# Mean-aggregating graph layer with batch norm, ReLU, residual and layer norm

A Trainium2 kernel in raw Bass, and a series of changes to it. Each change is traced through the code, then its result is given.

The tensor engine multiplies groups of 640 rows by combined weights split into high and low parts, and the rows go through `h_out` to `h_dram`. In a loop of turns, each pair u fills 256 destination slots, gathers rows of `x`, forms differences, multiplies them by the left weights and adds the scaled result `zz` to `h_dram` with an accumulating scatter issued by `add_z` on Pool. `load_sums` then reads each group back, and `take_sums`, `square` and `take_squares` collect column sums for the batch norm. A second phase scales, shifts, applies the ReLU, adds `x` and normalises each row. Semaphores order all of it: DMAs add 16 on completion, compute instructions add 1, and several double buffers count on one semaphore per parity.

## The inputs

The reference program's inputs, by name, type and shape:

~~~text
x: float32 [50000, 512]
src: int32 [75000]
dst: int32 [75000]
L0_gnn_W_l: float32 [512, 512]
L0_gnn_b_l: float32 [512]
L0_gnn_W_r: float32 [512, 512]
L0_gnn_gamma: float32 [512]
L0_gnn_beta: float32 [512]
~~~

## The kernel

This version passes the check below. Parts that the changes do not touch are left out, as marked.

~~~python
from contextlib import ExitStack
import concourse.bass as bass
from concourse import mybir
ALU = mybir.AluOpType
ACT = mybir.ActivationFunctionType
AX = mybir.AxisListType
F32 = mybir.dt.float32
F32R = mybir.dt.float32r
BF16 = mybir.dt.bfloat16
I32 = mybir.dt.int32
U32 = mybir.dt.uint32
P = 128
TG = 5
GR = TG * P
PW = 2 * P
WIN = 10
HW = (6, 7)
HOTS = sum(HW)
H1 = WIN - HW[1]
FRONT = 8
EARLY = 2
BEHIND = 1
REACH = 3
LAG = 3
EMPTY = 1 << 16
EPS = 1e-5
NB2 = 9
def largest_divisor(n, most):
    return max(k for k in range(1, most + 1) if n % k == 0)
def kernel_body(
    nc, x, xT_whole, xT_part, src, dst, wT_l, b_l, wT_r, gamma, beta, out
):
    N, D = x.shape
    E = src.shape[0]
    KC = D // P
    G = N // GR
    LAST = N - G * GR
    U = G
    TILES = -(-N // P)
    LAST_ROWS = N - (TILES - 1) * P
    EB = largest_divisor(E, P)
    NB = E // EB
    BP = largest_divisor(NB, P)
    BC = NB // BP
    HALF = WIN // 2 * U
    assert D == KC * P and KC * P == 512 and 0 < LAST <= P and N + 2 * P < EMPTY and HALF <= 512
    assert G % 2 == 0 and (G - FRONT) % 2 == 0 and WIN * EB >= PW and G > FRONT + 8 and NB2 < G - 2
    CW = D + 8
    sum_dram = nc.dram_tensor("sum_scratch", (N, CW), F32).ap()
    mean_dram = nc.dram_tensor("mean_scratch", (N, D), F32).ap()
    h_dram = nc.dram_tensor("h_scratch", (N + 2 * P, D), F32).ap()
    def rows_in(g):
        return LAST if isinstance(g, int) and g == G else P
    def tiles_in(g):
        return 1 if isinstance(g, int) and g == G else TG
    def group_of(t, g):
        if isinstance(g, int) and g == G:
            return t[G * GR:N, :]
        return t[bass.ds(g * GR, GR), :].rearrange("(p t) f -> p t f", t=TG)
    def part_of(tile, g):
        return tile[0:LAST, 0, :] if isinstance(g, int) and g == G else tile
    def stored(g):
        return 8 * (g - g % 2) + 16
    with ExitStack() as ctx:
        def sem(name):
            return ctx.enter_context(nc.semaphore(name))
        def allocator(stack, side="left"):
            return lambda name, shape, dt: stack.enter_context(nc.sbuf_tensor(name, shape, dt, side=side))
        def ps(name):
            return ctx.enter_context(nc.psum_tensor(name, [P, 512], F32))
# ... lines 71 to 146 left out
        dT_hi = [sr(f"dT_hi{h}", [P, KC, P], F32R) for h in range(2)]
        dT_lo = [sr(f"dT_lo{h}", [P, KC, P], F32R) for h in range(2)]
        general = ExitStack()
        sg = allocator(general, "right")
# ... lines 151 to 159 left out
        repeated = sg("repeated", [P, 1], F32)
        e_write = sg("e_write", [P, 1], U32)
        e_x = sg("e_x", [P, CW], F32)
        e_sum = sg("e_sum", [P, CW], F32)
        e_count = sg("e_count", [P, 1], F32)
        general.close()
        xn = sr("xn", [P, 2, D], F32)
        xf = sr("xf", [P, 2, 2, D], F32)
        xe = sr("xe", [P, D], F32)
        xe_hi = sr("xe_hi", [P, D], F32R)
        xe_lo = sr("xe_lo", [P, D], F32R)
        dd = sr("dd", [P, 2, D], F32)
        zz = sr("zz", [P, 2, D], F32)
        spread = sr("spread", [P, PW], F32R)
        hot = sr("hot", [P, HOTS, P], BF16)
        hotx = sr("hotx", [P, WIN, P], BF16)
        right.close()
        one.close()
        s2 = allocator(ctx)
        EARLY2, KEPT = 2, 6
        hx = s2("hx", [P, NB2, 2, TG, D], F32)
        places = (0, 1, 3, 4, 5, 6, 2, 7, 8)
        hb = [hx[:, i, 0] for i in places]
        xb = [hx[:, i, 1] for i in places]
        bn = [hb[NB2 - 1][:, i, :] for i in range(5)]
# ... lines 185 to 190 left out
        pd = [ps("pd0"), ps("pd1")]
        pe_, px, pz, psl, p6, p7 = (ps(n) for n in ("pe", "px", "pz", "psl", "p6", "p7"))
        banks = [(pe_, px), (pz, psl), (p6, p7)]
        spread_to, turned = (pe_, p6), (px, p7)
        turn = [pe_, px, pz, psl, *pd]
        inverse = [p7[:, 8 * r:8 * r + 8] for r in range(4)]
        s_wl_in, s_wr_in, s_src, s_dst, s_vec = (sem(n) for n in (
# ... lines 198 to 212 left out
        s_hot, s_slot, s_ct, s_idx, s_wgt = (sem(n) for n in (
            "one_hots_built", "slots_filled", "slots_copied", "indices_ready", "weights_ready"))
        s_is = sem("index_steps")
        s_gn = [sem(f"rows_gathered{h}") for h in range(2)]
        s_gf = [sem(f"neighbours_gathered{h}") for h in range(2)]
        s_ge = sem("extras_gathered")
        s_go = sem("gather_allowed")
        s_t, s_xeh, s_xel, s_spread = (sem(n) for n in (
            "differences_begun", "extras_hi", "extras_lo", "spread_ready"))
        s_e, s_d, s_x, s_dh, s_dl, s_z, s_ze = (sem(n) for n in (
            "extras_spread", "differences_ready", "differences_transposed", "dT_hi_ready", "dT_lo_ready",
            "z_summed", "z_copied"))
        s_sc = [sem(f"z_added{h}") for h in range(2)]
        s_sl = [sem(f"h_loaded{b}") for b in range(2)]
        s_sl_end = [sem(f"h_end_loaded{i}") for i in range(3)]
        s_a1, s_sq, s_a2 = sem("sums_taken"), sem("squares_ready"), sem("squares_taken")
        s_fz, s_fzd = sem("dump_cleared"), sem("dump_set")
        s_zero, s_zf, s_blk, s_sle, s_eq, s_er, s_sg, s_ss, s_sp, s_sa, s_scg = (sem(n) for n in (
            "zeros_ready", "general_sums_cleared", "block_free", "edges_loaded", "same_row_steps", "repeats_found",
            "sources_gathered", "sums_gathered", "block_summed", "sums_added", "sums_scattered"))
        s_ml, s_mc, s_mm, s_ms, s_mnext = (sem(n) for n in (
            "sums_loaded", "mean_steps", "means_ready", "means_stored", "means_written"))
        s_c = [sem(f"general_{n}") for n in ("loaded", "difference", "transposed", "hi", "lo", "product", "added",
                                             "stored", "squared", "taken")]
        s_done, s_bs, s_b1, s_b2, s_bnr = (sem(n) for n in (
            "phase_one_done", "columns_summed", "bn_vector", "bn_scalar", "bn_ready"))
        s_h2 = [sem(f"h2_loaded{i}") for i in range(NB2)]
# ... lines 240 to 242 left out
        s_mul, s_add, s_y, s_nm, s_q2, s_sd, s_rs, s_oa, s_od, s_on = (sem(n) for n in (
            "scaled", "shifted", "y_ready", "mean_ready", "squares2_ready", "deviation_ready", "offset_ready",
            "normalised_by_act", "inverse_ready", "normalised_by_dve"))
        block = ctx.enter_context(nc.Block())
        def lo_by_dve(g):
            return KC * g - KC * FRONT + 1
        def turns():
            return range(-EARLY, G + LAG + 1)
        later = [(g, t) for g in range(FRONT, G + 1) for t in range(tiles_in(g))]
        def tiles_by(u):
            if u < 0:
                return TG * (u + EARLY + 1)
            return min(len(later), TG * EARLY - (TG * EARLY - len(later)) * (u + 1) // (U - REACH))
        def tiles_at(u):
            return later[tiles_by(u - 1):tiles_by(u)]
        def lows(u, places):
            return lambda place: [g + 1 for i, (later_by, at) in enumerate(places) if at == place
                                  for n, (g, t) in enumerate(tiles_at(u - later_by)) if n == i and t == 2 and g < G]
        def pair_at(u):
            return u if 0 <= u < U else None
        def sums_of(g):
            return h_out[:, g % 2] if isinstance(g, int) and G - 2 <= g < G else hs[:, g % 2]
        def read_back(g):
            return s_sl_end[g - G + 2] if isinstance(g, int) and g >= G - 2 else s_sl[g % 2]
        def sums_at(u):
            return u - LAG if 0 <= u - LAG <= G else None
        def fine(k):
            return k < 1 or k >= G - 1
        def pieces(k):
            return ((0, 2), (2, TG)) if k == G - 1 else ((0, tiles_in(k)),)
        def scales(k):
            return [(t, t + 1) for t in range(tiles_in(k))] if k < 2 or fine(k) else [(0, tiles_in(k))]
        def scaled(k, t):
            return sum(len(scales(j)) for j in range(k)) + 1 + [a <= t < b for a, b in scales(k)].index(True)
        def means(k, t):
            return sum(tiles_in(j) if fine(j) else 1 for j in range(k)) + 1 + (t if fine(k) else 0)
        def by_vector(k):
            return k in (G - 2, G)
        def by_act(k):
            return sum(tiles_in(j) for j in range(k + 1) if not by_vector(j))
        def piece_of(t, k, a, b):
            return group_of(t, k)[:, a:b, :] if k < G else group_of(t, k)
        def piece(tile, k, a, b):
            return tile[:, a:b, :] if k < G else part_of(tile, k)
        @block.sync
        def _(sp):
            def load_xT(g):
                b = g % 2 if isinstance(g, int) else None
                sp.dma_start(raw[:, b, :, 0:LAST] if g == G else raw[:, b],
                             xT_part if g == G else xT_whole[g]).then_inc(s_xt[b], 16)
            load_xT(0)
            for s, w, m in ((s_wl_in, wT_l, 0), (s_wr_in, wT_r, 1)):
# ... lines 295 to 300 left out
            for h in range(2):
                sp.dma_start(h_dram[N + h * P:N + h * P + P, :], scale_b[:]).then_inc(s_fzd, 16)
            def after_group(g, b):
                if not isinstance(g, int) or g + 2 <= G:
                    sp.wait_ge(s_dm, TG * g + TG)
                    if isinstance(g, int) and g + 2 == G:
                        sp.dma_start(raw[:, b, :, 0:LAST], xT_part).then_inc(s_xt[b], 16)
                    else:
                        sp.dma_start(raw[:, b], xT_whole[g + 2]).then_inc(s_xt[b], 16)
                sp.wait_ge(s_ev, TG * g + tiles_in(g))
                sp.dma_start(group_of(h_dram, g), part_of(h_out[:, b], g)).then_inc(s_st[b], 16)
            for g in range(FRONT):
                after_group(g, g % 2)
            def load_sums(g):
                b = g % 2
                sp.wait_ge(s_st[b], stored(g))
                last = min(g + BEHIND, U - 1)
                for h in range(2):
                    sp.wait_ge(s_sc[h], 16 * (last + 1))
                if G - 2 <= g < G:
                    sp.wait_ge(s_st[0], stored(G))
                    sp.wait_ge(s_st[1], stored(G - 1))
                elif g >= 2:
                    sp.wait_ge(s_a2, g - 1 if g < G else G - 3)
                sp.dma_start(part_of(sums_of(g), g), group_of(h_dram, g)).then_inc(read_back(g), 16)
            def load2_h(k):
                i = k % NB2
                if k >= NB2:
                    sp.wait_ge(s_os[i], 16 * (k // NB2))
                for a, b in pieces(k):
                    sp.dma_start(piece(hb[i], k, a, b), piece_of(h_dram, k, a, b)).then_inc(s_h2[i] if a == 0 else s_h2e, 16)
            def load2_x(k):
                i = k % NB2
                sp.dma_start(part_of(xb[i], k), group_of(x, k)).then_inc(s_x2[i], 16)
            def load2(first, end):
                for k in range(first, end):
                    load2_h(k)
                    load2_x(k)
            sp.wait_ge(s_flag, 1)
            with sp.If(sp.value_load(left_over[0:1, 0:1], min_val=0, max_val=1) > 0):
# ... lines 341 to 360 left out
                def mean_tile(d, n):
                    rows = bass.ds(d * P, n)
                    sp.dma_start(e_sum[0:n, :], sum_dram[rows, :]).then_inc(s_ml, 16)
                    sp.wait_ge(s_mm, d + 1)
                    sp.dma_start(mean_dram[rows, :], e_x[0:n, 0:D]).then_inc(s_ms, 16)
                    sp.wait_ge(s_ms, 16 * d + 16)
                    sp.sem_inc(s_mnext, 1)
                with sp.Fori(0, TILES - 1) as d:
                    mean_tile(d, P)
                mean_tile(TILES - 1, LAST_ROWS)
                sp.wait_ge(s_st[0], stored(G))
                sp.wait_ge(s_st[1], stored(G - 1))
                sp.wait_ge(s_ev, TG * G + 1)
                def correct(g):
                    sp.dma_start(part_of(hs[:, 0], g), group_of(mean_dram, g)).then_inc(s_c[0], 16)
                    sp.dma_start(part_of(hs[:, 1], g), group_of(x, g)).then_inc(s_c[0], 16)
                    sp.dma_start(part_of(h_out[:, 0], g), group_of(h_dram, g)).then_inc(s_c[0], 16)
                    sp.wait_ge(s_c[6], TG * g + tiles_in(g))
                    sp.dma_start(group_of(h_dram, g), part_of(h_out[:, 0], g)).then_inc(s_c[7], 16)
                    sp.wait_ge(s_c[7], 16 * g + 16)
                    sp.sem_inc(s_mnext, 1)
# ... lines 382 to 408 left out
            def store2(k):
                i = k % NB2
                for a, b in pieces(k):
                    if by_vector(k):
                        sp.wait_ge(s_on, 1 + (k == G) * TG + b - 1)
                    else:
                        sp.wait_ge(s_oa, by_act(k) - tiles_in(k) + b)
                    sp.dma_start(piece_of(out, k, a, b), piece(hb[i], k, a, b)).then_inc(s_os[i], 16)
# ... lines 417 to 422 left out
            for i in range(NB2):
                sp.wait_ge(s_os[i], 16 * sum(len(pieces(k)) for k in range(i, G + 1, NB2)))
        @block.tensor
        def _(pe):
            def product(g, b, t):
                n, i = rows_in(g), (b + t) % 2
                cols = slice(t * P, t * P + n)
                if t == 0:
                    if isinstance(g, int) and g <= FRONT:
                        pe.wait_ge(s_xlp, KC * g + (KC if g > 0 else 1))
                    else:
                        pe.wait_ge(s_xlp, KC * FRONT + KC)
# ... lines 435 to 447 left out
            def sum_blocks():
                pe.wait_ge(s_const, 2)
                pe.wait_ge(s_tot, 1)
                pe.matmul(psl[0:BP, 0:BC], tri[0:BP, 0:BP], tot_b[:], start=True, stop=False)
                for s in range(1, BC):
                    last = pe.matmul(psl[0:BP, s:BC], ones_b[0:BP, 0:BP], tot_b[:, 0:BC - s], start=False, stop=s == BC - 1)
                last.then_inc(s_base, 1)
            def find_first():
                pe.wait_ge(s_before, 1)
                for c in range(BC):
                    last = pe.matmul(p6[:, 0:U], ones_b[0:BP, :], before[:, c, :], start=c == 0, stop=c == BC - 1)
                last.then_inc(s_first, 1)
# ... lines 460 to 473 left out
            def half(t, j):
                return t[0:EB, j * WIN // 2:(j + 1) * WIN // 2, :].rearrange("p w u -> p (w u)")
            def rank_slots():
                pe.wait_ge(s_slot0, 1)
                pe.wait_ge(s_got, 14)
                for j in range(2):
                    last = pe.matmul(banks[0][j][0:EB, 0:HALF], tri[0:EB, 0:EB], half(b2["slot"], j), start=True, stop=True)
                last.then_inc(s_rank, 1)
            def rank_extras():
                pe.wait_ge(s_member, 1)
                for j in range(2):
                    pe.matmul(banks[1][j][0:EB, 0:HALF], tri[0:EB, 0:EB], half(b2["member"], j), start=True, stop=False)
                    last = pe.matmul(banks[1][j][0:EB, 0:HALF], ones_b[0:EB, 0:EB], half(b2["sofar"], j),
                                     start=False, stop=True)
                last.then_inc(s_xrank, 1)
            def sum_cover():
                pe.wait_ge(s_cov, 1)
                pe.matmul(p6[0:1, 0:1], cov[0:EB, 0:1], ones_ff[0:EB, 0:1], start=True, stop=False)
                pe.matmul(p6[0:1, 0:1], qs[0:BP, :], ones_ff[0:BP, 0:1], start=False, stop=True).then_inc(s_covs, 1)
# ... lines 493 to 505 left out
            def fill_slots(u):
                pe.wait_ge(s_hot, u + 1)
                pe.wait_ge(s_ct, u + 1)
                for h in range(2):
                    for i in range(HW[h]):
                        pe.matmul(psl[:, 8 * h:8 * h + 6], hot[0:EB, HW[0] * h + i, :], vals[0:EB, i + H1 * h, u, :],
                                  start=i == 0, stop=i == HW[h] - 1)
                for w in range(WIN):
                    last = pe.matmul(psl[:, 16:20], hotx[0:EB, w, :], valsx[0:EB, w, u, :], start=w == 0, stop=w == WIN - 1)
                last.then_inc(s_slot, 1)
# ... lines 516 to 524 left out
            def transpose_difference(u, h):
                pe.wait_ge(s_d, 2 * u + h + 1)
                if u > 0:
                    pe.wait_ge(s_dl, 2 * u + h - 1)
                for kc in range(KC):
                    last = pe.transpose(turned[h][:, kc * P:(kc + 1) * P], dd[:, h, kc * P:(kc + 1) * P], ident[:])
                last.then_inc(s_x, 1)
            def times_wl(out_bank, n, h=0):
                for kc in range(KC):
                    hi, lo = dT_hi[h][:, kc, 0:n], dT_lo[h][:, kc, 0:n]
                    pe.matmul(out_bank[0:n, :], hi, wl["hi"][:, kc, :], start=kc == 0, stop=False)
                    pe.matmul(out_bank[0:n, :], hi, wl["lo"][:, kc, :], start=False, stop=False)
                    last = pe.matmul(out_bank[0:n, :], lo, wl["hi"][:, kc, :], start=False, stop=kc == KC - 1)
                return last
            def correction(u, h):
                if 2 * u + h == 0:
                    pe.wait_ge(s_wll, KC)
                pe.wait_ge(s_dl, 2 * u + h + 1)
                if 2 * u + h > 0:
                    pe.wait_ge(s_ze, 2 * u + h)
                times_wl(pz, P, h).then_inc(s_z, 1)
            def sum_columns(m, acc, tiles):
                for t in tiles:
                    last = pe.matmul(pd[m][:], ones_ff[:], acc[:, t, :], start=t == 1, stop=t == 0)
                return last
            pe.wait_ge(s_flag, 1)
            with pe.If(pe.value_load(left_over[0:1, 0:1], min_val=0, max_val=1) > 0):
# ... lines 552 to 562 left out
                def correct(g, t):
# ... lines 564 to 572 left out
                    if t > 0 or not isinstance(g, int):
                        pe.wait_ge(s_c[6], TG * g + t)
                    times_wl(pz, n).then_inc(s_c[5], 1)
                pe.wait_ge(s_wll, KC)
                with pe.Fori(0, G) as g:
# ... lines 578 to 580 left out
                pe.wait_ge(s_done, 1)
                for m, acc in enumerate((acc1, acc2)):
                    sum_columns(m, acc, range(1, TG))
                    last = sum_columns(m, acc, (0,))
                last.then_inc(s_bs, 1)
            with pe.Else():
                for u in turns():
                    a, tiles = pair_at(u), tiles_at(u)
                    def plain(i):
                        for g, t in tiles[i:i + 1]:
                            product(g, g % 2, t)
                    if a is not None:
                        spread_extras(a, 0)
                    plain(0)
                    if a is not None:
                        spread_extras(a, 1)
                    plain(1)
                    if a is not None:
                        transpose_difference(a, 0)
                    plain(2)
                    if a is not None:
                        transpose_difference(a, 1)
                    if len(tiles) == TG:
                        plain(3)
                    if a is not None:
                        correction(a, 0)
                    plain(3 if len(tiles) < TG else 4)
                    if u + 2 < U:
                        fill_slots(u + 2)
                    if a is not None:
                        correction(a, 1)
                pe.wait_ge(s_a1, G)
                sum_columns(0, acc1, range(1, TG))
                pe.wait_ge(s_a2, G)
                sum_columns(1, acc2, range(1, TG))
                pe.wait_ge(s_a1, G + 1)
                sum_columns(0, acc1, (0,))
                pe.wait_ge(s_a2, G + 1)
                sum_columns(1, acc2, (0,)).then_inc(s_bs, 1)
        @block.scalar
        def _(act):
            def x_high(g, b, kc):
                n = LAST if isinstance(g, int) and g == G else GR
                if kc == 0:
                    act.wait_ge(s_xt[b], 8 * (g - b) + 16)
                    if not isinstance(g, int) or g >= 2:
                        act.wait_ge(s_dm, TG * g - TG)
                act.activation(x_hi[:, b, kc, 0:n], raw[:, b, kc, 0:n], ACT.Copy).then_inc(s_xh, 1)
            def copy_h(g, b, t):
                n = rows_in(g)
                act.wait_ge(s_dm, TG * g + t + 1)
                if t == 0 and (not isinstance(g, int) or g >= 2):
                    act.wait_ge(s_st[b], 8 * (g - b))
                act.activation(h_out[0:n, b, t, :], pd[(b + t) % 2][0:n, :], ACT.Copy).then_inc(s_ev, 1)
            def copy_window(a):
                if a == 0:
                    act.wait_ge(s_cast, 1)
                act.wait_ge(s_win, 2 * a + 2)
                for j in range(2):
                    act.activation(got[0:EB, a, j * WIN // 2:(j + 1) * WIN // 2, :].rearrange("p w u -> p (w u)"),
                                   banks[a % 3][j][0:EB, 0:HALF], ACT.Copy).then_inc(s_got, 1)
            act.dma_start(src_i[:, :, 0:EB], src.rearrange("(c b p) -> b c p", b=BP, p=EB)).then_inc(s_src, 16)
            wide, block = EB + 2, BP * EB
            def blocks(first, pattern):
                return bass.AP(dst.tensor, first * EB - 1, [*pattern, [1, wide]])
# ... lines 646 to 653 left out
            for kc in range(KC):
                act.wait_ge(s_wc, kc + 1)
                act.activation(wc["hi"][:, kc, :], w_raw[:, 1, kc, :], ACT.Copy).then_inc(s_wch, 1)
            for kc in range(KC):
                x_high(1, 1, kc)
            between = {(2, 3): range(7)}
            for g in range(FRONT):
                for t in range(TG):
                    copy_h(g, g % 2, t)
                    if g >= 1 and t < KC:
                        x_high(g + 1, (g + 1) % 2, t)
                    if g == 0 and t < KC:
                        act.activation(wl["hi"][:, t, :], w_raw[:, 0, t, :], ACT.Copy).then_inc(s_wlh, 1)
                    for a in between.get((g, t), ()):
                        copy_window(a)
            def extras_high(u):
                act.wait_ge(s_ge, 16 * u + 16)
                if u > 0:
                    act.wait_ge(s_e, 2 * u)
                act.activation(xe_hi[:], xe[:], ACT.Copy).then_inc(s_xeh, 1)
            def difference_high(u, h):
                act.wait_ge(s_x, 2 * u + h + 1)
                if u > 0:
                    act.wait_ge(s_z, 2 * u + h - 1)
                act.activation(dT_hi[h][:].rearrange("p c r -> p (c r)"), turned[h][:], ACT.Copy).then_inc(s_dh, 1)
            def copy_z(u, h):
                act.wait_ge(s_z, 2 * u + h + 1)
                act.wait_ge(s_wgt, u + 1)
                if u > 0:
                    act.wait_ge(s_sc[h], 16 * u)
                act.activation(zz[:, h, :], pz[:], ACT.Copy, scale=wgt[:, u % 4, h:h + 1]).then_inc(s_ze, 1)
            def square(g, t):
                n = rows_in(g)
                if t == 0:
                    act.wait_ge(s_a1, g + 1)
                act.activation(sums_of(g)[0:n, t, :], sums_of(g)[0:n, t, :], ACT.Square).then_inc(s_sq, 1)
            act.wait_ge(s_flag, 1)
            with act.If(act.value_load(left_over[0:1, 0:1], min_val=0, max_val=1) > 0):
                with act.Fori(0, (G - FRONT) // 2 - 1) as q:
                    for b in range(2):
                        for t in range(TG):
                            copy_h(2 * q + (FRONT + b), b, t)
                            if t < KC:
                                x_high(2 * q + (FRONT + b + 1), 1 - b, t)
                for g in range(G - 2, G + 1):
                    for t in range(tiles_in(g)):
                        copy_h(g, g % 2, t)
                        if t < KC and g < G:
                            x_high(g + 1, (g + 1) % 2, t)
                def correct(g):
                    for t in range(tiles_in(g)):
                        n = rows_in(g)
                        act.wait_ge(s_c[2], TG * g + t + 1)
                        if t > 0 or not isinstance(g, int):
                            act.wait_ge(s_c[5], TG * g + t)
                        act.activation(dT_hi[0][:, :, 0:n], px[:].rearrange("p (c r) -> p c r", c=KC)[:, :, 0:n],
                                       ACT.Copy).then_inc(s_c[3], 1)
                    act.wait_ge(s_c[6], TG * g + tiles_in(g))
                    act.activation(part_of(hs[:, 1], g), part_of(h_out[:, 0], g), ACT.Square).then_inc(s_c[8], 1)
                with act.Fori(0, G) as g:
                    correct(g)
                correct(G)
            with act.Else():
                for u in turns():
                    a, s, sp_ = pair_at(u), sums_at(u), sums_at(u - 1)
                    tiles = tiles_at(u)
                    def plain(ts):
                        for g, t in ts:
                            copy_h(g, g % 2, t)
                            if t in (1, 2) and g < G:
                                for kc in (2 * t - 2, 2 * t - 1):
                                    x_high(g + 1, (g + 1) % 2, kc)
# ... lines 726 to 745 left out
            act.wait_ge(s_bs, 1)
            act.activation(bn[1], pd[0][:], ACT.Square, scale=1.0 / N).then_inc(s_b2, 1)
            act.wait_ge(s_b1, 2)
            act.activation(bn[3], bn[2], ACT.Sqrt, bias=eps_c[:]).then_inc(s_b2, 1)
            def means2(k, a, b):
                n, r = rows_in(k), k % 4
                act.wait_ge(s_y, TG * k + b)
                act.activation(nm2[0:n, r, a:b], sum2[0:n, r, a:b], ACT.Copy, scale=-1.0 / D).then_inc(s_nm, 1)
            def squares2(k):
                i, n = k % NB2, rows_in(k)
# ... lines 756 to 764 left out
                act.activation(sd2[0:n, k % 4, 0:tiles_in(k)], ssq2[0:n, k % 4, 0:tiles_in(k)], ACT.Sqrt,
                               bias=eps_c[0:n], scale=1.0 / D).then_inc(s_sd, 1)
            def normalise(k):
                i, n = k % NB2, rows_in(k)
                act.wait_ge(s_rs, k + 1)
                for t in range(tiles_in(k)):
                    act.activation(hb[i][0:n, t, :], xb[i][0:n, t, :], ACT.Identity, bias=nr2[0:n, k % 4, t:t + 1],
                                   scale=rs2[0:n, k % 4, t:t + 1]).then_inc(s_oa, 1)
            for k in range(G + 2):
                if k <= G:
# ... lines 775 to 780 left out
        def _(dve):
            steps = {s_pv: 0, s_gv: 0, s_is: 0}
            def link(ins, s=s_pv):
                steps[s] += 1
                ins.then_inc(s, 1)
                dve.wait_ge(s, steps[s])
# ... lines 787 to 795 left out
            def low_weights(kc):
                dve.wait_ge(s_wch, kc + 1)
                dve.tensor_tensor(wc["lo"][:, kc, :], w_raw[:, 1, kc, :], wc["hi"][:, kc, :].bitcast(F32),
                                  ALU.subtract).then_inc(s_wcl, 1)
# ... lines 800 to 850 left out
            def each(t):
                return t[a].unsqueeze(1).to_broadcast([EB, WIN, U])
# ... lines 853 to 912 left out
            def x_low(g, b, kc):
                n = LAST if isinstance(g, int) and g == G else GR
                dve.wait_ge(s_xh, KC * g + kc + 1)
                dve.tensor_tensor(x_lo[:, b, kc, 0:n], raw[:, b, kc, 0:n], x_hi[:, b, kc, 0:n].bitcast(F32),
                                  ALU.subtract).then_inc(s_xld, 1)
            def one_hots(u):
                if u > 0:
                    dve.wait_ge(s_slot, u)
                dve.tensor_tensor(hot[a], iota_b[a].unsqueeze(1).to_broadcast([EB, HOTS, P]),
                                  rel[a, u].unsqueeze(2).to_broadcast([EB, HOTS, P]), ALU.is_equal)
                dve.tensor_tensor(hotx[a], iota1_b[a].unsqueeze(1).to_broadcast([EB, WIN, P]),
                                  xr[a, u].unsqueeze(2).to_broadcast([EB, WIN, P]), ALU.is_equal).then_inc(s_hot, 1)
            def indices(u):
                k = u % 4
                if u >= 4:
                    for h in range(2):
                        dve.wait_ge(s_sc[h], 16 * (u - 3))
                dve.wait_ge(s_slot, u + 1)
                dve.tensor_copy(ct[:, k, :], psl[:, 0:24]).then_inc(s_ct, 1)
                dve.wait_ge(s_ct, u + 2)
                view = ct[:, k, :].rearrange("p (a b) -> p a b", b=8)
                dve.scalar_tensor_tensor(idxf[:], view[:, :, 0:2], 256.0, view[:, :, 2:4], ALU.mult, ALU.add)
                dve.tensor_scalar(ndeg[:, k, :], view[:, 0:2, 4], -1.0, None, ALU.mult)
                link(dve.tensor_tensor(cnt[:], view[:, 0:2, 4], view[:, 0:2, 5], ALU.add), s_is)
                dve.tensor_scalar(gi[:, k, :], idxf[:].rearrange("p a b -> p (a b)"), float(EMPTY), None, ALU.add)
                dve.scalar_tensor_tensor(si[:, k, :], idxf[:, 0:2, 0], float(EMPTY), dump[:], ALU.add, ALU.min).then_inc(s_idx, 1)
                link(dve.tensor_scalar(cmax[:], cnt[:], 1.0, None, ALU.max), s_is)
                link(dve.reciprocal(inv[:], cmax[:]), s_is)
                dve.scalar_tensor_tensor(wgt[:, k, :], cnt[:], 1.0, inv[:], ALU.min, ALU.mult).then_inc(s_wgt, 1)
            def begin(u, h):
                dve.wait_ge(s_gn[h], 16 * u + 16)
                dve.wait_ge(s_gf[h], 16 * u + 16)
                dve.wait_ge(s_wgt, u + 1)
                b = u % 2
                dve.scalar_tensor_tensor(xf[:, b, h, :], xn[:, h, :], ndeg[:, u % 4, h:h + 1], xf[:, b, h, :],
                                         ALU.mult, ALU.add).then_inc(s_t, 1)
            def extras_low(u):
                dve.wait_ge(s_xeh, u + 1)
                dve.tensor_tensor(xe_lo[:], xe[:], xe_hi[:].bitcast(F32), ALU.subtract).then_inc(s_xel, 1)
                if u > 0:
                    dve.wait_ge(s_e, 2 * u)
                dve.tensor_scalar(spread[:], iota1_f[:], ct[:, u % 4, 17:18], None, ALU.is_equal).then_inc(s_spread, 1)
            def difference(u, h):
                dve.wait_ge(s_e, 2 * u + h + 1)
                dve.wait_ge(s_t, 2 * u + h + 1)
                if u > 0:
                    dve.wait_ge(s_x, 2 * u + h - 1)
                dve.tensor_tensor(dd[:, h, :], spread_to[h][:], xf[:, u % 2, h, :], ALU.add).then_inc(s_d, 1)
            def difference_low(u, h):
                dve.wait_ge(s_dh, 2 * u + h + 1)
                if u > 0:
                    dve.wait_ge(s_z, 2 * u + h - 1)
                dve.tensor_tensor(dT_lo[h][:].rearrange("p c r -> p (c r)"), turned[h][:],
                                  dT_hi[h][:].rearrange("p c r -> p (c r)").bitcast(F32), ALU.subtract).then_inc(s_dl, 1)
            def take_sums(g):
                n, t = rows_in(g), tiles_in(g)
                dve.wait_ge(read_back(g), stored(g) if g < G - 2 else 16)
                dve.wait_ge(s_clear, 1)
                if g > 0:
                    dve.wait_ge(s_a1, g)
                dve.tensor_tensor(acc1[0:n, 0:t], acc1[0:n, 0:t], sums_of(g)[0:n, 0:t], ALU.add).then_inc(s_a1, 1)
            def take_squares(g):
                n, t = rows_in(g), tiles_in(g)
                dve.wait_ge(s_sq, TG * g + t)
                if g > 0:
                    dve.wait_ge(s_a2, g)
                dve.tensor_tensor(acc2[0:n, 0:t], acc2[0:n, 0:t], sums_of(g)[0:n, 0:t], ALU.add).then_inc(s_a2, 1)
            dve.wait_ge(s_flag, 1)
            with dve.If(dve.value_load(left_over[0:1, 0:1], min_val=0, max_val=1) > 0):
                with dve.Fori(0, (G - FRONT) // 2 - 1) as q:
                    for b in range(2):
                        for kc in range(KC):
                            x_low(2 * q + (FRONT + b + 1), 1 - b, kc)
# ... lines 986 to 1018 left out
                def correct(g):
# ... lines 1020 to 1023 left out
                    for t in range(tiles):
# ... lines 1025 to 1027 left out
                        dve.wait_ge(s_c[5], TG * g + t + 1)
                        dve.tensor_tensor(h_out[0:m, 0, t, :], pz[0:m, :], h_out[0:m, 0, t, :], ALU.add).then_inc(s_c[6], 1)
                    dve.wait_ge(s_c[6], TG * g + tiles)
                    dve.tensor_tensor(acc1[0:m, 0:tiles], acc1[0:m, 0:tiles], h_out[0:m, 0, 0:tiles], ALU.add)
                    dve.wait_ge(s_c[8], g + 1)
                    dve.tensor_tensor(acc2[0:m, 0:tiles], acc2[0:m, 0:tiles], hs[0:m, 1, 0:tiles], ALU.add).then_inc(s_c[9], 1)
                    dve.wait_ge(s_c[9], g + 1)
                with dve.Fori(0, G) as g:
# ... lines 1036 to 1038 left out
            with dve.Else():
# ... lines 1040 to 1042 left out
                    def x_lows(place):
                        for g in low(place):
                            for kc in range(KC):
                                x_low(g, g % 2, kc)
# ... lines 1047 to 1073 left out
                take_squares(G)
                dve.wait_ge(s_a1, G + 1)
                dve.wait_ge(s_a2, G + 1)
                dve.sem_inc(s_done, 1)
# ... lines 1078 to 1091 left out
            def shift(k, t):
                i, n, m = k % NB2, rows_in(k), TG * k + t
                dve.wait_ge(s_mul, scaled(k, t))
                if m >= len(turn):
                    dve.wait_ge(s_y, m - len(turn) + 1)
                dve.tensor_tensor(turn[m % len(turn)][0:n, :], hb[i][0:n, t, :], p6[0:n, :], ALU.add).then_inc(s_add, 1)
            def sum_y(k, t):
                i, n, m = k % NB2, rows_in(k), TG * k + t
                dve.wait_ge(s_add, m + 1)
                dve.scalar_tensor_tensor(xb[i][0:n, t, :], turn[m % len(turn)][0:n, :], 0.0, xb[i][0:n, t, :],
                                         ALU.max, ALU.add, accum_out=sum2[0:n, k % 4, t:t + 1]).then_inc(s_y, 1)
            def invert(k):
                n, r, t = rows_in(k), k % 4, tiles_in(k)
                dve.wait_ge(s_sd, k + 1)
                dve.reciprocal(inverse[r][0:n, 0:t], sd2[0:n, r, 0:t]).then_inc(s_od, 1)
                dve.reciprocal(rs2[0:n, r, 0:t], sd2[0:n, r, 0:t])
                dve.wait_ge(s_od, k + 1)
                dve.tensor_tensor(nr2[0:n, r, 0:t], nm2[0:n, r, 0:t], inverse[r][0:n, 0:t], ALU.mult).then_inc(s_rs, 1)
            def normalise(k):
                i, n = k % NB2, rows_in(k)
                dve.wait_ge(s_rs, k + 1)
                for t in range(tiles_in(k)):
                    dve.tensor_scalar(hb[i][0:n, t, :], xb[i][0:n, t, :], nm2[0:n, k % 4, t:t + 1], rs2[0:n, k % 4, t:t + 1],
                                      ALU.add, ALU.mult).then_inc(s_on, 1)
# ... lines 1116 to 1134 left out
        def _(pool):
            def number(t, pattern, base, channel):
                return pool.iota(t, pattern, base=base, channel_multiplier=channel, allow_small_or_imprecise_dtypes=True)
# ... lines 1138 to 1154 left out
            def x_low(g, b, kc):
                n = LAST if isinstance(g, int) and g == G else GR
                pool.wait_ge(s_xh, KC * g + kc + 1)
                pool.tensor_tensor(x_lo[:, b, kc, 0:n], raw[:, b, kc, 0:n],
                                   x_hi[:, b, kc, 0:n].bitcast(F32), ALU.subtract).then_inc(s_xlp, 1)
# ... lines 1160 to 1174 left out
            def indexed(out, table, of, index, scatter=False):
                by = bass.IndirectOffsetOnAxis(ap=index, axis=0)
                return pool.indirect_dma_start(out=table if scatter else out, out_offset=by if scatter else None,
                                               in_=out if scatter else table, in_offset=None if scatter else by,
                                               bounds_check=of - 1, oob_is_err=False)
# ... lines 1180 to 1194 left out
            with pool.Else():
# ... lines 1196 to 1198 left out
                pool.wait_ge(s_clear, 2)
                def gather(u, h):
                    k, b = u % 4, u % 2
                    if h == 0:
                        pool.wait_ge(s_idx, u + 1)
                        if u >= 1:
                            pool.wait_ge(s_xel, u)
                        indexed(xe[:], x[:, :], N, gi[:, k, 4:5]).then_inc(s_ge, 16)
                    if u >= 1:
                        pool.wait_ge(s_t, 2 * u - 1 + h)
                    if u >= 2:
                        pool.wait_ge(s_d, 2 * u - 3 + h)
                    indexed(xn[:, h, :], x[:, :], N, gi[:, k, 2 * h:2 * h + 1]).then_inc(s_gn[h], 16)
                    indexed(xf[:, b, h, :], x[:, :], N, gi[:, k, 2 * h + 1:2 * h + 2]).then_inc(s_gf[h], 16)
                def add_z(u, h):
                    pool.wait_ge(s_ze, 2 * u + h + 1)
                    if u == 0 and h == 0:
                        pool.wait_ge(s_fzd, 32)
                    if h == 0:
                        for g in (u + REACH - 2, u + REACH - 1):
                            g = min(g, G if g % 2 == G % 2 else G - 1)
                            pool.wait_ge(s_st[g % 2], stored(g))
                    by = bass.IndirectOffsetOnAxis(ap=si[:, u % 4, h:h + 1], axis=0)
                    pool.indirect_dma_start(out=h_dram[:, :], out_offset=by, in_=zz[:, h, :], in_offset=None,
                                            bounds_check=N + 2 * P - 1, oob_is_err=True,
                                            compute_op=ALU.add).then_inc(s_sc[h], 16)
                for u in turns():
                    p = pair_at(u)
                    if pair_at(u - 1) is not None:
                        add_z(u - 1, 1)
                    if pair_at(u + 1) is not None:
                        gather(u + 1, 0)
                    if pair_at(u + 1) is not None:
                        gather(u + 1, 1)
                    if p is not None:
                        add_z(p, 0)
            pool.wait_ge(s_bnr, 1)
            for k in range(G + 1):
                i, n = k % NB2, rows_in(k)
                for j, (a, b) in enumerate(scales(k)):
                    pool.wait_ge(s_h2[i], 16 * (k // NB2) + 16)
                    if any(0 < p[0] < b for p in pieces(k)):
                        pool.wait_ge(s_h2e, 16)
                    pool.tensor_tensor(hb[i][0:n, a:b], hb[i][0:n, a:b],
                                       scale_b[0:n].unsqueeze(1).to_broadcast([n, b - a, D]), ALU.mult).then_inc(s_mul, 1)
def kernel(**inputs):
# ... lines 1245 to 1265 left out
    args = [nc.dram_tensor(name, a.shape, mybir.dt.from_np(a.dtype), kind="ExternalInput").ap()
            for name, a in arrays.items()]
    out = nc.dram_tensor("out", x.shape, F32, kind="ExternalOutput").ap()
# ... lines 1269 to 1271 left out
~~~

## The check

Each version is built for the chip and then run in the instruction-level simulator with its race detector on. The run must end, and the outputs must be finite and agree with the reference within bounds. A version can fail by a data race (a PSUM bank conflict among them), a semaphore race, a deadlock, NaN or inf, wrong values, a read of memory that it has not written, or a refusal by the build. The simulator fills memory that was never written with NaN and refuses most reads of bytes that still belong to an earlier tile.

## Change 1, to the kernel above

~~~diff
--- before.py
+++ after.py
@@ -966,7 +966,7 @@
                                   dT_hi[h][:].rearrange("p c r -> p (c r)").bitcast(F32), ALU.subtract).then_inc(s_dl, 1)
             def take_sums(g):
                 n, t = rows_in(g), tiles_in(g)
-                dve.wait_ge(read_back(g), stored(g) if g < G - 2 else 16)
+                dve.wait_ge(read_back(g), stored(g) if g < G else 16)
                 dve.wait_ge(s_clear, 1)
                 if g > 0:
                     dve.wait_ge(s_a1, g)
~~~

The change makes `take_sums` wait for `stored(g)` instead of 16 on `read_back(g)` for groups G - 2 and G - 1, leaving the wait for group G at 16. Two things are to be checked: whether the `s_sl_end` semaphores of groups G - 2 and G - 1 receive increments up to `stored(g)`, and whether `s_a1` still advances to every count that `square` and the tensor engine await.

`load_sums(g)` issues one `dma_start` into `sums_of(g)` with `.then_inc(read_back(g), 16)`. For g = G - 2 and G - 1, `read_back` returns `s_sl_end[0]` and `s_sl_end[1]`, and it gives neither of them to another group. Each of these semaphores therefore ends at 16. The assert makes G even and larger than FRONT + 8 = 16, so `stored(G - 2)` is 8 * (G - 2) + 16 = 8G, at least 144, and `stored(G - 1)` is the same number. The wait in `take_sums(G - 2)` cannot be met.

`take_sums` raises `s_a1` by 1 per group and first waits for it at g, so `s_a1` stands at G - 2 when the vector engine parks. On the scalar engine `square(G - 2, 0)` waits for G - 1. On the tensor engine `pe.wait_ge(s_a1, G)` waits for G. Only the parked engine raises `s_a1`, and no load is left that would raise `s_sl_end[0]`, so all three engines wait for ever.

Verdict: it deadlocks.

Result: the version deadlocked.

~~~text
DeadlockException: Deadlock detected!
simulate(): machine quiescent with 51 timeline(s) still parked — deadlock:
  core 0 I-12779: parked on DeviceAcquire { device: Engine { engine: PE, component: WAIT_STAGE }, role: OTHER, parts: DeviceParts { mask: 65535, mode: 0 } }
  core 0 I-12779: parked on SemWait { wait: SyncWait { sync_type: semaphore, id: 171, ant_name: Some("sums_taken"), wait_mode: sem_ge_imm, wait_value: Some(78), wait_reg: None }, receive_overhead_ns: 29 }
  core 0 I-12780: parked on DeviceAcquire { device: Engine { engine: PE, component: WAIT_STAGE }, role: OTHER, parts: DeviceParts { mask: 65535, mode: 0 } }
  core 0 I-12781: parked on DeviceAcquire { device: Engine { engine: PE, component: WAIT_STAGE }, role: OTHER, parts: DeviceParts { mask: 65535, mode: 0 } }
[cut]
~~~

## Change 2, to the kernel above

This one passes the check and is taken as given; a later change starts from it.

~~~diff
--- before.py
+++ after.py
@@ -22,6 +22,7 @@
 BEHIND = 1
 REACH = 3
 LAG = 3
+HELD = 4
 EMPTY = 1 << 16
 EPS = 1e-5
 NB2 = 9
@@ -169,7 +170,7 @@
         xe_hi = sr("xe_hi", [P, D], F32R)
         xe_lo = sr("xe_lo", [P, D], F32R)
         dd = sr("dd", [P, 2, D], F32)
-        zz = sr("zz", [P, 2, D], F32)
+        zz = sr("zz", [P, 2, 2, D], F32)
         spread = sr("spread", [P, PW], F32R)
         hot = sr("hot", [P, HOTS, P], BF16)
         hotx = sr("hotx", [P, WIN, P], BF16)
@@ -222,7 +223,7 @@
         s_e, s_d, s_x, s_dh, s_dl, s_z, s_ze = (sem(n) for n in (
             "extras_spread", "differences_ready", "differences_transposed", "dT_hi_ready", "dT_lo_ready",
             "z_summed", "z_copied"))
-        s_sc = [sem(f"z_added{h}") for h in range(2)]
+        s_sc = [[sem(f"z_added{h}_{b}") for b in range(2)] for h in range(2)]
         s_sl = [sem(f"h_loaded{b}") for b in range(2)]
         s_sl_end = [sem(f"h_end_loaded{i}") for i in range(3)]
         s_a1, s_sq, s_a2 = sem("sums_taken"), sem("squares_ready"), sem("squares_taken")
@@ -252,7 +253,9 @@
         def tiles_by(u):
             if u < 0:
                 return TG * (u + EARLY + 1)
-            return min(len(later), TG * EARLY - (TG * EARLY - len(later)) * (u + 1) // (U - REACH))
+            if u >= U - REACH:
+                return len(later)
+            return TG * EARLY + (len(later) - HELD - TG * EARLY) * (u + 1) // (U - REACH)
         def tiles_at(u):
             return later[tiles_by(u - 1):tiles_by(u)]
         def lows(u, places):
@@ -316,7 +319,8 @@
                 sp.wait_ge(s_st[b], stored(g))
                 last = min(g + BEHIND, U - 1)
                 for h in range(2):
-                    sp.wait_ge(s_sc[h], 16 * (last + 1))
+                    for v in (last - 1, last):
+                        sp.wait_ge(s_sc[h][v % 2], 16 * (v // 2) + 16)
                 if G - 2 <= g < G:
                     sp.wait_ge(s_st[0], stored(G))
                     sp.wait_ge(s_st[1], stored(G - 1))
@@ -679,9 +683,9 @@
             def copy_z(u, h):
                 act.wait_ge(s_z, 2 * u + h + 1)
                 act.wait_ge(s_wgt, u + 1)
-                if u > 0:
-                    act.wait_ge(s_sc[h], 16 * u)
-                act.activation(zz[:, h, :], pz[:], ACT.Copy, scale=wgt[:, u % 4, h:h + 1]).then_inc(s_ze, 1)
+                if u > 1:
+                    act.wait_ge(s_sc[h][u % 2], 16 * (u // 2))
+                act.activation(zz[:, u % 2, h, :], pz[:], ACT.Copy, scale=wgt[:, u % 4, h:h + 1]).then_inc(s_ze, 1)
             def square(g, t):
                 n = rows_in(g)
                 if t == 0:
@@ -926,7 +930,7 @@
                 k = u % 4
                 if u >= 4:
                     for h in range(2):
-                        dve.wait_ge(s_sc[h], 16 * (u - 3))
+                        dve.wait_ge(s_sc[h][u % 2], 16 * (u // 2) - 16)
                 dve.wait_ge(s_slot, u + 1)
                 dve.tensor_copy(ct[:, k, :], psl[:, 0:24]).then_inc(s_ct, 1)
                 dve.wait_ge(s_ct, u + 2)
@@ -1212,6 +1216,8 @@
                     indexed(xf[:, b, h, :], x[:, :], N, gi[:, k, 2 * h + 1:2 * h + 2]).then_inc(s_gf[h], 16)
                 def add_z(u, h):
                     pool.wait_ge(s_ze, 2 * u + h + 1)
+                    if u > 0:
+                        pool.wait_ge(s_sc[h][(u - 1) % 2], 16 * ((u - 1) // 2) + 16)
                     if u == 0 and h == 0:
                         pool.wait_ge(s_fzd, 32)
                     if h == 0:
@@ -1219,17 +1225,16 @@
                             g = min(g, G if g % 2 == G % 2 else G - 1)
                             pool.wait_ge(s_st[g % 2], stored(g))
                     by = bass.IndirectOffsetOnAxis(ap=si[:, u % 4, h:h + 1], axis=0)
-                    pool.indirect_dma_start(out=h_dram[:, :], out_offset=by, in_=zz[:, h, :], in_offset=None,
+                    pool.indirect_dma_start(out=h_dram[:, :], out_offset=by, in_=zz[:, u % 2, h, :], in_offset=None,
                                             bounds_check=N + 2 * P - 1, oob_is_err=True,
-                                            compute_op=ALU.add).then_inc(s_sc[h], 16)
+                                            compute_op=ALU.add).then_inc(s_sc[h][u % 2], 16)
                 for u in turns():
                     p = pair_at(u)
+                    if pair_at(u + 1) is not None:
+                        gather(u + 1, 0)
+                        gather(u + 1, 1)
                     if pair_at(u - 1) is not None:
                         add_z(u - 1, 1)
-                    if pair_at(u + 1) is not None:
-                        gather(u + 1, 0)
-                    if pair_at(u + 1) is not None:
-                        gather(u + 1, 1)
                     if p is not None:
                         add_z(p, 0)
             pool.wait_ge(s_bnr, 1)
~~~

## Change 3, on top of change 2

~~~diff
--- before.py
+++ after.py
@@ -970,11 +970,11 @@
                                   dT_hi[h][:].rearrange("p c r -> p (c r)").bitcast(F32), ALU.subtract).then_inc(s_dl, 1)
             def take_sums(g):
                 n, t = rows_in(g), tiles_in(g)
-                dve.wait_ge(read_back(g), stored(g) if g < G - 2 else 16)
+                dve.wait_ge(s_sl[g % 2], stored(g))
                 dve.wait_ge(s_clear, 1)
                 if g > 0:
                     dve.wait_ge(s_a1, g)
-                dve.tensor_tensor(acc1[0:n, 0:t], acc1[0:n, 0:t], sums_of(g)[0:n, 0:t], ALU.add).then_inc(s_a1, 1)
+                dve.tensor_tensor(acc1[0:n, 0:t], acc1[0:n, 0:t], hs[0:n, g % 2, 0:t], ALU.add).then_inc(s_a1, 1)
             def take_squares(g):
                 n, t = rows_in(g), tiles_in(g)
                 dve.wait_ge(s_sq, TG * g + t)
~~~

The change makes `take_sums` wait on `s_sl[g % 2]` for `stored(g)` and add from `hs[:, g % 2]` for every group, without `read_back` and `sums_of`. Two things are to be checked: whether `s_sl[g % 2]` reaches `stored(g)` for groups G - 2, G - 1 and G, and whether `hs[:, g % 2]` holds the rows that `load_sums` read back for each of those groups.

`load_sums(g)` still increments `read_back(g)`. That is `s_sl[g % 2]` only below G - 2; groups G - 2, G - 1 and G go to the three `s_sl_end` semaphores. G is even, so `s_sl[0]` receives groups 0, 2, ..., G - 4, which is G/2 - 1 loads and 8G - 16. `take_sums(G - 2)` now waits on it for `stored(G - 2)` = 8G and falls 16 short. `s_sl[1]` also stops at 8G - 16 against 8G for G - 1, and group G asks `s_sl[0]` for 8G + 16. The vector engine parks with `s_a1` at G - 2. `square(G - 2, 0)` waits for G - 1, `pe.wait_ge(s_a1, G)` waits for G, and only `take_sums` raises that count.

`sums_of` sends the loads of G - 2 and G - 1 into `h_out[:, g % 2]`. `hs[:, 0]` and `hs[:, 1]` then hold groups G - 4 and G - 3, which `square` overwrites in place with squares; of the last three groups only G is loaded into `hs`. The add would therefore take wrong rows, but it stands behind the wait that is never met, so the deadlock comes first.

Verdict: it deadlocks.

Result: the version deadlocked.

~~~text
DeadlockException: Deadlock detected!
simulate(): machine quiescent with 51 timeline(s) still parked — deadlock:
  core 0 I-1148: parked on SemWait { wait: SyncWait { sync_type: semaphore, id: 204, ant_name: Some("phase_one_done"), wait_mode: sem_ge_imm, wait_value: Some(1), wait_reg: None }, receive_overhead_ns: 0 }
  core 0 I-12937: parked on DeviceAcquire { device: Engine { engine: PE, component: WAIT_STAGE }, role: OTHER, parts: DeviceParts { mask: 65535, mode: 0 } }
  core 0 I-12937: parked on SemWait { wait: SyncWait { sync_type: semaphore, id: 173, ant_name: Some("sums_taken"), wait_mode: sem_ge_imm, wait_value: Some(78), wait_reg: None }, receive_overhead_ns: 29 }
  core 0 I-12938: parked on DeviceAcquire { device: Engine { engine: PE, component: WAIT_STAGE }, role: OTHER, parts: DeviceParts { mask: 65535, mode: 0 } }
[cut]
~~~

## Change 4, to the kernel above

~~~diff
--- before.py
+++ after.py
@@ -224,7 +224,7 @@
             "z_summed", "z_copied"))
         s_sc = [sem(f"z_added{h}") for h in range(2)]
         s_sl = [sem(f"h_loaded{b}") for b in range(2)]
-        s_sl_end = [sem(f"h_end_loaded{i}") for i in range(3)]
+        s_sle2 = sem("h_end_loaded")
         s_a1, s_sq, s_a2 = sem("sums_taken"), sem("squares_ready"), sem("squares_taken")
         s_fz, s_fzd = sem("dump_cleared"), sem("dump_set")
         s_zero, s_zf, s_blk, s_sle, s_eq, s_er, s_sg, s_ss, s_sp, s_sa, s_scg = (sem(n) for n in (
@@ -263,7 +263,7 @@
         def sums_of(g):
             return h_out[:, g % 2] if isinstance(g, int) and G - 2 <= g < G else hs[:, g % 2]
         def read_back(g):
-            return s_sl_end[g - G + 2] if isinstance(g, int) and g >= G - 2 else s_sl[g % 2]
+            return s_sle2 if g == G else s_sl[g % 2]
         def sums_at(u):
             return u - LAG if 0 <= u - LAG <= G else None
         def fine(k):
@@ -966,7 +966,7 @@
                                   dT_hi[h][:].rearrange("p c r -> p (c r)").bitcast(F32), ALU.subtract).then_inc(s_dl, 1)
             def take_sums(g):
                 n, t = rows_in(g), tiles_in(g)
-                dve.wait_ge(read_back(g), stored(g) if g < G - 2 else 16)
+                dve.wait_ge(read_back(g), stored(g) if g < G else 16)
                 dve.wait_ge(s_clear, 1)
                 if g > 0:
                     dve.wait_ge(s_a1, g)
~~~

The change replaces the three `s_sl_end` semaphores with one for group G, so groups G - 2 and G - 1 count on `s_sl[g % 2]` up to `stored(g)`. Two things are to be checked: whether the increments of `s_sl[g % 2]` add up to `stored(g)` for those two groups, and whether the preceding load on that semaphore has landed before `load_sums` issues the next.

`read_back` now gives `s_sl[0]` to groups 0, 2, ..., G - 2 and `s_sl[1]` to groups 1, 3, ..., G - 1. Each list has G/2 loads of 16, which makes 8G, and `stored(G - 2)` and `stored(G - 1)` are both 8 * (G - 2) + 16 = 8G. Group G gets its 16 on `s_sle2`. The totals agree.

`take_sums(G - 3)` waits for `s_sl[1]` at 8G - 16, and `load_sums(G - 1)` raises it from there to 8G. An ordinary load waits on `s_a2`, which `take_squares` raises only after the wait two groups back has passed. `load_sums(G - 1)` takes the branch `if G - 2 <= g < G:` and waits on `s_st` and `s_sc` alone. Those need pair U - 1 of turn G - 1, while `sums_at(G)` is G - 3, a turn later. Both loads can thus be in flight on `s_sl[1]`. The Trainium skill's "DMA: Bandwidth & Descriptors" says that early engine completions of a second DMA can fill the first one's count, so the wait can pass with rows of G - 3 missing from `hs[:, 1]`.

Verdict: it fails with a semaphore race.

Result: the version failed with a semaphore race.

~~~text
SemaphoreRace: SP (I-973) increments semaphore 167:h_loaded1 from 608 to 624 and is not ordered after DVE (I-22674)'s wait for it >= 608, which can be met by SP (I-951) (incremented it to 608) and also by this update: on hardware the wait may pass after either.
~~~
